# Setup matmul for the folded key and query weights, placement of the next batch's adjacency transposes in the first frame, and a semaphore clean-up

A Trainium2 kernel in raw Bass, reviewed for correctness before it was run.

## The reference

~~~python
import numpy as np
import jax
import jax.numpy as jnp
def _softmax(x, axis=-1):
    return jax.nn.softmax(x, axis=axis)
def _gelu(x):
    return jax.nn.gelu(x, approximate=True)
def _silu(x):
    return jax.nn.silu(x)
def _sigmoid(x):
    return jax.nn.sigmoid(x)
def _layernorm(x, axis=-1, eps=1e-05):
    m = jnp.mean(x, axis=axis, keepdims=True)
    v = jnp.var(x, axis=axis, keepdims=True)
    return (x - m) / jnp.sqrt(v + eps)
def _scatter_add(tgt, idx, src, axis=0):
    return tgt.at[idx].add(src)
def _segment_sum(src, seg, n):
    return jax.ops.segment_sum(src, seg, n)
kernel_name = 'mk_adj_preln_d2_adj_r2_b9fc50'
def setup_inputs(seed: int=0):
    np.random.seed(seed)
    _w = jnp.asarray
    def _rec_inputs():
        import jax
        import jax.numpy as jnp
        _gk = jax.random.key(seed)
        x = -0.0005207 + 1.001 * jax.random.normal(jax.random.fold_in(_gk, 1), (8, 1024, 128), jnp.float32)
        _a = jax.random.bernoulli(jax.random.fold_in(_gk, 2), 0.00390625, (8, 1024, 1024))
        _a = jnp.logical_or(_a, jnp.swapaxes(_a, -1, -2))
        _a = jnp.logical_or(_a, jnp.eye(1024, dtype=bool))
        _af = _a.astype(jnp.float32)
        adj = _af
        return (x, adj)
    x, adj = _rec_inputs()
    def _L0_gnn_setup():
        import jax, jax.numpy as jnp
        import numpy as np
        DIM = 128
        HEADS = 8
        BS = 8
        N = 512
        NEG = -1000000000.0
        key = jax.random.key(seed)
        ks = jax.random.split(key, 8)
        feats = jax.random.normal(ks[0], (BS, N, DIM), dtype=jnp.float32)
        adj_mat = (jax.random.uniform(ks[1], (BS, N, N)) < 0.1).astype(jnp.float32)
        s = 1.0 / np.sqrt(DIM)
        fc_w = jax.random.normal(ks[2], (DIM, DIM * HEADS), dtype=jnp.float32) * s
        fc_b = jnp.zeros((DIM * HEADS,), dtype=jnp.float32)
        q_w = jax.random.normal(ks[3], (DIM, 1), dtype=jnp.float32) * s
        q_b = jnp.zeros((1,), dtype=jnp.float32)
        k_w = jax.random.normal(ks[4], (DIM, 1), dtype=jnp.float32) * s
        k_b = jnp.zeros((1,), dtype=jnp.float32)
        fp_w = jax.random.normal(ks[5], (DIM * HEADS, DIM), dtype=jnp.float32) * (1.0 / np.sqrt(DIM * HEADS))
        fp_b = jnp.zeros((DIM,), dtype=jnp.float32)
        return {'feats': feats, 'adj_mat': adj_mat, 'fc_w': fc_w, 'fc_b': fc_b, 'q_w': q_w, 'q_b': q_b, 'k_w': k_w, 'k_b': k_b, 'fp_w': fp_w, 'fp_b': fp_b}
    _L0_gnn_all = _L0_gnn_setup()
    _L0_gnn_in = {k: v for k, v in _L0_gnn_all.items() if k in ('fc_w', 'fc_b', 'q_w', 'q_b', 'k_w', 'k_b', 'fp_w', 'fp_b')}
    del _L0_gnn_all
    def _L1_gnn_setup():
        import jax, jax.numpy as jnp
        import numpy as np
        from jax import lax
        DIM = 128
        EPS = 1e-05
        def _bn(h, g, b, m, v):
            scale = g / jnp.sqrt(v + EPS)
            return h * scale[None, :, None] + (b - m * scale)[None, :, None]
        def _conv1d(h, w, pad):
            return lax.conv_general_dilated(h, w, window_strides=(1,), padding=[(pad, pad)], dimension_numbers=('NCH', 'OIH', 'NCH'))
        key = jax.random.key(seed)
        ks = jax.random.split(key, 16)
        bs, n, d = (16, 1024, DIM)
        s = 0.05
        return {'x': jax.random.normal(ks[0], (bs, n, d), jnp.float32), 'mask': jnp.ones((bs, n, n), jnp.float32), 'w_se': jax.random.normal(ks[1], (3, d), jnp.float32) * s, 'b_se': jnp.zeros((3,), jnp.float32), 'conv1_w': jax.random.normal(ks[2], (d, d, 1), jnp.float32) * s, 'bn1_g': jnp.ones((d,), jnp.float32), 'bn1_b': jnp.zeros((d,), jnp.float32), 'bn1_m': jnp.zeros((d,), jnp.float32), 'bn1_v': jnp.ones((d,), jnp.float32), 'conv2_w': jax.random.normal(ks[3], (d, d, 17), jnp.float32) * s, 'bn2_g': jnp.ones((d,), jnp.float32), 'bn2_b': jnp.zeros((d,), jnp.float32), 'bn2_m': jnp.zeros((d,), jnp.float32), 'bn2_v': jnp.ones((d,), jnp.float32), 'w_msg': jax.random.normal(ks[4], (d, d), jnp.float32) * s, 'b_msg': jnp.zeros((d,), jnp.float32), 'w_ih': jax.random.normal(ks[5], (3 * d, 2 * d), jnp.float32) * s, 'b_ih': jnp.zeros((3 * d,), jnp.float32), 'w_hh': jax.random.normal(ks[6], (3 * d, d), jnp.float32) * s, 'b_hh': jnp.zeros((3 * d,), jnp.float32)}
    _L1_gnn_all = _L1_gnn_setup()
    _L1_gnn_in = {k: v for k, v in _L1_gnn_all.items() if k in ('w_se', 'b_se', 'conv1_w', 'bn1_g', 'bn1_b', 'bn1_m', 'bn1_v', 'conv2_w', 'bn2_g', 'bn2_b', 'bn2_m', 'bn2_v', 'w_msg', 'b_msg', 'w_ih', 'b_ih', 'w_hh', 'b_hh')}
    del _L1_gnn_all
    return {'x': x, 'adj': adj, 'L0_gnn_fc_w': _L0_gnn_in['fc_w'], 'L0_gnn_fc_b': _L0_gnn_in['fc_b'], 'L0_gnn_q_w': _L0_gnn_in['q_w'], 'L0_gnn_q_b': _L0_gnn_in['q_b'], 'L0_gnn_k_w': _L0_gnn_in['k_w'], 'L0_gnn_k_b': _L0_gnn_in['k_b'], 'L0_gnn_fp_w': _L0_gnn_in['fp_w'], 'L0_gnn_fp_b': _L0_gnn_in['fp_b'], 'L1_gnn_w_se': _L1_gnn_in['w_se'], 'L1_gnn_b_se': _L1_gnn_in['b_se'], 'L1_gnn_conv1_w': _L1_gnn_in['conv1_w'], 'L1_gnn_bn1_g': _L1_gnn_in['bn1_g'], 'L1_gnn_bn1_b': _L1_gnn_in['bn1_b'], 'L1_gnn_bn1_m': _L1_gnn_in['bn1_m'], 'L1_gnn_bn1_v': _L1_gnn_in['bn1_v'], 'L1_gnn_conv2_w': _L1_gnn_in['conv2_w'], 'L1_gnn_bn2_g': _L1_gnn_in['bn2_g'], 'L1_gnn_bn2_b': _L1_gnn_in['bn2_b'], 'L1_gnn_bn2_m': _L1_gnn_in['bn2_m'], 'L1_gnn_bn2_v': _L1_gnn_in['bn2_v'], 'L1_gnn_w_msg': _L1_gnn_in['w_msg'], 'L1_gnn_b_msg': _L1_gnn_in['b_msg'], 'L1_gnn_w_ih': _L1_gnn_in['w_ih'], 'L1_gnn_b_ih': _L1_gnn_in['b_ih'], 'L1_gnn_w_hh': _L1_gnn_in['w_hh'], 'L1_gnn_b_hh': _L1_gnn_in['b_hh']}
def reference(x, adj, L0_gnn_fc_w, L0_gnn_fc_b, L0_gnn_q_w, L0_gnn_q_b, L0_gnn_k_w, L0_gnn_k_b, L0_gnn_fp_w, L0_gnn_fp_b, L1_gnn_w_se, L1_gnn_b_se, L1_gnn_conv1_w, L1_gnn_bn1_g, L1_gnn_bn1_b, L1_gnn_bn1_m, L1_gnn_bn1_v, L1_gnn_conv2_w, L1_gnn_bn2_g, L1_gnn_bn2_b, L1_gnn_bn2_m, L1_gnn_bn2_v, L1_gnn_w_msg, L1_gnn_b_msg, L1_gnn_w_ih, L1_gnn_b_ih, L1_gnn_w_hh, L1_gnn_b_hh):
    import jax
    import jax.numpy as jnp
    def _L0_gnn_ref(feats, adj_mat, fc_w, fc_b, q_w, q_b, k_w, k_b, fp_w, fp_b):
        import jax, jax.numpy as jnp
        import numpy as np
        DIM = 128
        HEADS = 8
        BS = 8
        N = 512
        NEG = -1000000000.0
        bs, n, dim = feats.shape
        feat_proj = (feats @ fc_w + fc_b).reshape(bs, n, HEADS, dim).transpose(0, 2, 1, 3)
        q = feat_proj @ q_w + q_b
        k = feat_proj @ k_w + k_b
        logits = q + jnp.swapaxes(k, -1, -2)
        masked = logits + (1.0 - adj_mat[:, None]) * NEG
        masked = jax.nn.leaky_relu(masked, negative_slope=0.01)
        attn = jax.nn.softmax(masked, axis=-1)
        out = attn @ feat_proj
        out = out.transpose(0, 2, 1, 3).reshape(bs, n, HEADS * dim)
        out = out @ fp_w + fp_b + feats
        return jax.nn.sigmoid(out)
    def _L1_gnn_ref(x, mask, w_se, b_se, conv1_w, bn1_g, bn1_b, bn1_m, bn1_v, conv2_w, bn2_g, bn2_b, bn2_m, bn2_v, w_msg, b_msg, w_ih, b_ih, w_hh, b_hh):
        import jax, jax.numpy as jnp
        import numpy as np
        from jax import lax
        DIM = 128
        EPS = 1e-05
        def _bn(h, g, b, m, v):
            scale = g / jnp.sqrt(v + EPS)
            return h * scale[None, :, None] + (b - m * scale)[None, :, None]
        def _conv1d(h, w, pad):
            return lax.conv_general_dilated(h, w, window_strides=(1,), padding=[(pad, pad)], dimension_numbers=('NCH', 'OIH', 'NCH'))
        d = x.shape[-1]
        xc = jnp.transpose(x, (0, 2, 1))
        h = _bn(_conv1d(xc, conv1_w, 0), bn1_g, bn1_b, bn1_m, bn1_v)
        h = jax.nn.relu(h)
        h = _bn(_conv1d(h, conv2_w, 8), bn2_g, bn2_b, bn2_m, bn2_v)
        x_conv = jnp.transpose(jax.nn.relu(h + xc), (0, 2, 1))
        s = x @ w_se.T + b_se
        sq = jnp.sum(s * s, axis=-1)
        dist = sq[:, :, None] + sq[:, None, :] - 2.0 * jnp.einsum('bnd,bmd->bnm', s, s)
        A = jnp.exp(-dist) * mask
        msg = jax.nn.relu(x @ w_msg.T + b_msg)
        x_nmp = jnp.einsum('bnm,bmd->bnd', A, msg)
        x_in = jnp.concatenate([x_conv, x_nmp], axis=-1)
        gi = x_in @ w_ih.T + b_ih
        gh = x @ w_hh.T + b_hh
        gi_r, gi_z, gi_n = (gi[..., :d], gi[..., d:2 * d], gi[..., 2 * d:])
        gh_r, gh_z, gh_n = (gh[..., :d], gh[..., d:2 * d], gh[..., 2 * d:])
        r = jax.nn.sigmoid(gi_r + gh_r)
        z = jax.nn.sigmoid(gi_z + gh_z)
        nn_ = jnp.tanh(gi_n + r * gh_n)
        return (1.0 - z) * nn_ + z * x
    h = jnp.maximum(_layernorm(x, axis=-1), 0.0)
    x = x + _L0_gnn_ref(h, adj, L0_gnn_fc_w, L0_gnn_fc_b, L0_gnn_q_w, L0_gnn_q_b, L0_gnn_k_w, L0_gnn_k_b, L0_gnn_fp_w, L0_gnn_fp_b)
    h = jnp.maximum(_layernorm(x, axis=-1), 0.0)
    x = x + _L1_gnn_ref(h, adj, L1_gnn_w_se, L1_gnn_b_se, L1_gnn_conv1_w, L1_gnn_bn1_g, L1_gnn_bn1_b, L1_gnn_bn1_m, L1_gnn_bn1_v, L1_gnn_conv2_w, L1_gnn_bn2_g, L1_gnn_bn2_b, L1_gnn_bn2_m, L1_gnn_bn2_v, L1_gnn_w_msg, L1_gnn_b_msg, L1_gnn_w_ih, L1_gnn_b_ih, L1_gnn_w_hh, L1_gnn_b_hh)
    return x
_drawn_inputs = setup_inputs
def setup_inputs(seed=0):
    import zlib
    import numpy as np
    out = dict(_drawn_inputs(seed))
    spreads = {'L0_gnn_fc_b': (0.0, 0.47),
     'L0_gnn_fp_b': (0.0, 0.491),
     'L1_gnn_b_se': (0.0, 0.8),
     'L1_gnn_bn1_g': (1.0, 0.6),
     'L1_gnn_bn1_b': (0.0, 0.428),
     'L1_gnn_bn1_m': (0.0, 0.398),
     'L1_gnn_bn1_v': (1.0, 0.6),
     'L1_gnn_bn2_g': (1.0, 0.6),
     'L1_gnn_bn2_b': (0.0, 0.748),
     'L1_gnn_bn2_m': (0.0, 0.62),
     'L1_gnn_bn2_v': (1.0, 0.6),
     'L1_gnn_b_msg': (0.0, 0.1),
     'L1_gnn_b_ih': (0.0, 0.319),
     'L1_gnn_b_hh': (0.0, 0.492)}
    factors = {'L0_gnn_q_w': 8.0, 'L0_gnn_k_w': 4.163}
    for name, (base, spread) in spreads.items():
        noise = np.random.default_rng([zlib.crc32(name.encode()), seed]).standard_normal(out[name].shape)
        drawn = base * np.exp(spread * noise) if base else spread * noise
        out[name] = jnp.asarray(drawn.astype(out[name].dtype))
    for name, factor in factors.items():
        out[name] = (out[name] * factor).astype(out[name].dtype)
    return out
~~~

## The kernel before

This version passed the check below.

Parts that the change does not touch are left out, as marked.

~~~python
import math
from contextlib import ExitStack
import concourse.bass as bass
from concourse import mybir
F32 = mybir.dt.float32
F32R = mybir.dt.float32r
BF16 = mybir.dt.bfloat16
ALU = mybir.AluOpType
ACT = mybir.ActivationFunctionType
AX = mybir.AxisListType
P = 128
R_ROWS = 2
KERNS = 4
RING = 9
TAPS = 17
PAD = TAPS // 2
EPS = 1e-5
SLOPE = 0.01
HALF_C = math.exp(30.0)
HALF_SPAN = (1.0 - SLOPE) / 2
def wait(eng, sem, value):
    if isinstance(value, int) and value <= 0:
        return
    eng.wait_ge(sem, value)
def wait_apart(eng, sem, value, passed):
    eng.wait_ge(sem, value)
    eng.sem_inc(passed, 1)
def build(nc, x, adj, fc_w, fc_b, q_w, q_b, k_w, k_b, fp_w, fp_b, w_se, b_se, conv1_w, bn1_g, bn1_b, bn1_m,
          bn1_v, conv2_w, bn2_g, bn2_b, bn2_m, bn2_v, w_msg, b_msg, w_ih, b_ih, w_hh, b_hh, out, r_dram):
    B, N, D = x.shape
    H = fc_w.shape[1] // D
    T = N // P
    HALF = N // 2
    W = D + 1
    S = w_se.shape[0]
    LAST = B - 1
    assert D == P and H == 8 and T == 8 and HALF == 512 and B % 2 == 0
    AM_SPLIT = T // 2
    SCALED_BY_ACT = (0, 1, 2, 7)
    ROWS_PROD, ROWS_SQ_N, ROWS_SQ_M = (0, 4), (32, 2), (64, 2)
    DIST_ROWS = 64 + 2 * S
    assert 4 * S <= 32
    PER = (H + 1) * T
    HEAD_AT = [0, 8, 16, 24, 32, 48, 56, 64]
    KERNEL_AT = list(range(40, 48))
# ... lines 46 to 69 left out
    with ExitStack() as ctx:
        def sb(name, shape, dt=F32):
            return ctx.enter_context(nc.sbuf_tensor(name, shape, dt))
        def psum(name, shape):
            return ctx.enter_context(nc.psum_tensor(name, shape, F32))
        def sem(name):
            return ctx.enter_context(nc.semaphore(name))
# ... lines 77 to 180 left out
        BANKS = [(0, 3), (3, 6), (6, 8)]
        slot_o = o_ps[:, 0:2, :].rearrange("p c n -> p (c n)")
        def o_block(n):
            return o_ps[:, n // 3, (n % 3) * W:(n % 3 + 1) * W]
        consts_ready = sem("consts_ready")
        fc_loaded = sem("fc_loaded")
        w_loaded = sem("w_loaded")
        w_rest_loaded = sem("w_rest_loaded")
        w_late_loaded = sem("w_late_loaded")
        w_reps_ready = sem("w_reps_ready")
        setup_filled = sem("setup_filled")
        setup_copied = sem("setup_copied")
        taps_hi_ready = sem("taps_hi_ready")
        w_ih_split = sem("w_ih_split")
        taps_split = sem("taps_split")
        bias_ready = sem("bias_ready")
        bias_late_ready = sem("bias_late_ready")
        bn_step = sem("bn_step")
        passed = {e: sem(f"{e}_waits_passed") for e in ("sync", "pool", "vector")}
        x_loaded = sem("x_loaded")
        adj_cast = sem("adj_cast")
        ident_16_ready = sem("ident_16_ready")
        adj_turned = sem("adj_turned")
        adj_t_ready = sem("adj_t_ready")
        h0_turned = sem("h0_turned")
        h0_t_ready = sem("h0_t_ready")
        k_scored = sem("k_scored")
        k_ready = sem("k_ready")
        k_part_ready = sem("k_part_ready")
        k_part_turned = sem("k_part_turned")
        k_max_ready = sem("k_max_ready")
        k_diag_ready = sem("k_diag_ready")
        k_max_spread = sem("k_max_spread")
        k_shift_ready = sem("k_shift_ready")
# ... lines 215 to 274 left out
        ADJ_BANKS = [slot_b[:, 0:HALF].bitcast(BF16), slot_b[:, HALF:N].bitcast(BF16)]
        ADJ_TAPS = (6, 9, 12, 15)
# ... lines 277 to 303 left out
        TAP_JOBS = 3
        TAPS_PER_JOB = 8
        FIRST_COPIES, ALL_COPIES = 3, 5
        N_LOADS, N_REST_LOADS, N_LATE_LOADS = 3, 4, 29
        N_CONSTS = 11
        blk = ctx.enter_context(nc.Block())
        @blk.sync
        def _(sp):
            def load(dst, src):
                sp.dma_start(dst, src).then_inc(w_loaded, 16)
            def load_late(dst, src):
                sp.dma_start(dst, src).then_inc(w_late_loaded, 16)
            def col(v):
                return v.rearrange("(p a) -> p a", a=1)
            def row(v, cols):
                return v.rearrange("(a n) -> a n", a=1).to_broadcast([P, cols])
            def load_rest(dst, src):
                sp.dma_start(dst, src).then_inc(w_rest_loaded, 16)
            sp.dma_start(fc_raw, fc_w).then_inc(fc_loaded, 16)
            load(qk_raw[:, 0:1], q_w)
            load(qk_raw[:, 1:2], k_w)
            sp.dma_start(x_in[0][:, :, :], blocks(x, 0)).then_inc(x_loaded, 16)
            with nc.allow_non_contiguous_dma(reason="bias vectors of a few hundred numbers, once"):
                load(fcb_raw, fc_b.rearrange("(h k) -> k h", k=D))
            load_rest(qk_b[:, 0:1], row(q_b, 1))
            load_rest(qk_b[:, 1:2], row(k_b, 1))
            load_rest(fp_raw, fp_w.rearrange("(h k) d -> k h d", k=D))
            load_rest(b_out[:, :], row(fp_b, D))
            def late_loads():
                load_late(ih_raw, w_ih.rearrange("(g p) i -> p g i", p=P))
                load_late(hh_raw, w_hh.rearrange("(g p) i -> p g i", p=P))
                load_late(msg_raw, w_msg)
                load_late(conv1_raw, conv1_w.rearrange("o i k -> o (i k)"))
                load_late(conv2_raw, conv2_w)
                load_late(se_raw[0:S, :], w_se)
                for i, vec in enumerate((bn1_g, bn1_b, bn1_m, bn1_v, bn2_g, bn2_b, bn2_m, bn2_v)):
                    load_late(bn[:, i // 4, i % 4:i % 4 + 1], col(vec))
                load_late(b_msg_row[:, :], row(b_msg, D))
                with nc.allow_non_contiguous_dma(reason="bias vectors of a few hundred numbers, once"):
# ... lines 343 to 366 left out
        def _(pool):
            def load_adj(b, i):
                rows = adj[b].rearrange("(s t p) m -> s p t m", p=P, s=2)
                wait(pool, adj_turned, T * b + T // 2 * i)
                pool.dma_start(adj_rows[:, :, :], rows[i]).then_inc(adj_cast, 16)
            pool.memset(ident[:, :], 0.0).then_inc(consts_ready, 1)
            pool.memset(b_dist[:, :], 0.0).then_inc(consts_ready, 1)
            pool.memset(ones[:, :], 1.0).then_inc(consts_ready, 1)
            pool.memset(minus_half[:, :], -0.5).then_inc(consts_ready, 1)
            pool.memset(w_dist[:, :], 0.0).then_inc(consts_ready, 1)
# ... lines 377 to 380 left out
            pool.wait_ge(consts_ready, 7)
            pool.memset(b_dist[32:32 + 2 * S, 0:1], -1.0).then_inc(consts_ready, 1)
            pool.wait_ge(consts_ready, 8)
            pool.memset(b_dist[64:64 + 2 * S, 1:2], -1.0).then_inc(consts_ready, 1)
            pool.wait_ge(consts_ready, 9)
            pool.memset(dist_scale[0:32, 0:1], 2.0).then_inc(consts_ready, 1)
# ... lines 387 to 390 left out
            def rstd_batch_norms():
                pool.wait_ge(bn_step, 1)
                pool.tensor_tensor(bn_tmp[:, :, 1], bn_tmp[:, :, 0], minus_half[:, 0:2], ALU.pow).then_inc(bn_step, 1)
            def rstd(layer, b, part=None):
                s, span = ln[layer], block_span(part)
                wait_apart(pool, s["s_mv"], count(b, part), passed["pool"])
                pool.tensor_scalar(s["var"][:, span], s["mv"][:, span, 1], EPS, None, ALU.add).then_inc(s["s_var"], 1)
                pool.wait_ge(s["s_var"], count(b, part))
                pool.tensor_tensor(s["rstd"][:, span], s["var"][:, span], minus_half[:, span],
                                   ALU.pow).then_inc(s["s_rstd"], 1)
            def start_y(b):
                pool.wait_ge(ln[0]["s_out"], b + 1)
                wait(pool, y_tanh_ready, b)
                pool.tensor_tensor(y[:, :, :], h0[:, :, :], b_out[:, None, :].to_broadcast([P, T, D]),
                                   ALU.add).then_inc(y_ready, 1)
            rstd(0, 0)
            load_adj(0, 1)
# ... lines 408 to 417 left out
                    rstd(0, b + 1)
                    load_adj(b + 1, 1)
            frames(pool, frame)
            rstd(1, LAST, 0)
            rstd(1, LAST, 1)
        @blk.tensor
        def _(pe):
            pe.wait_ge(consts_ready, N_CONSTS)
            pe.wait_ge(fc_loaded, 16)
            for h in range(H):
                last = pe.transpose(block(slot_a, h), block(fc_raw, h), ident[:, :])
            last.then_inc(setup_filled, 1)
            pe.wait_ge(setup_copied, 1)
            pe.wait_ge(w_loaded, 16 * N_LOADS)
            pe.wait_ge(w_reps_ready, 3)
            for h in range(H):
                for i in range(2):
                    pe.matmul(bias_ps[:, i * H + h:i * H + h + 1], fc_t[:, h, :], qk_raw[:, 1 - i:2 - i], start=True,
                              stop=True)
            pe.matmul(bias_ps[:, 2 * H:3 * H], k_rep, fcb_raw, start=True, stop=True)
            last = pe.matmul(bias_ps[:, 3 * H:4 * H], q_rep, fcb_raw, start=True, stop=True)
            last.then_inc(setup_filled, 1)
            def turn_late_weights(h):
                if h == 1:
                    pe.wait_ge(w_late_loaded, 16 * N_LATE_LOADS)
                    for g in range(3):
                        for i in range(2):
                            pe.transpose(block(slot_a, 3 * i + g), block(ih_raw[:, g, :], i), ident[:, :])
                    pe.transpose(block(slot_a, 6), msg_raw, ident[:, :])
                    last = pe.transpose(block(slot_a, 7), conv1_raw, ident[:, :])
                elif h == 2:
                    pe.wait_ge(w_ih_split, 1)
                    for g in range(3):
                        pe.transpose(block(slot_a, g), hh_raw[:, g, :], ident[:, :])
                    last = pe.transpose(slot_a[:, 3 * P:3 * P + S], se_raw[0:S, :], ident[0:S, 0:S])
                else:
# ... lines 454 to 461 left out
            def turn_h0(b, after):
# ... lines 463 to 466 left out
                last.then_inc(h0_turned, 1)
            def turn_adj(b, k, bank, after=()):
                pe.wait_ge(adj_cast, 32 * b + 16 * (k // (T // 2) + 1))
                for a in after:
# ... lines 471 to 482 left out
            def turn_key_max(b):
                pe.wait_ge(k_part_ready, b + 1)
                pe.transpose(kt_ps, k_part[:, :], ident[:, :]).then_inc(k_part_turned, 1)
            def spread_key_max(b):
                pe.wait_ge(k_diag_ready, b + 1)
                pe.matmul(km_ps, ones[0:H, :], k_diag[:, :], start=True, stop=True).then_inc(k_max_spread, 1)
            def turn_r(b):
                pe.wait_ge(r_col_ready, b + 1)
                pe.matmul(rt_ps, r_col[:, :, :].rearrange("p h t -> p (h t)"), ident[:, :], start=True,
                          stop=True).then_inc(r_turned, 1)
            def head_values(b, parity, h, after):
                wait(pe, values_ready, H * b + h)
# ... lines 495 to 632 left out
            def frame(b, parity, prev, next_):
                L = b - 1
# ... lines 635 to 637 left out
                for h, following in steps(b, prev, next_):
                    scaled = (values_ready, H * b + h + 2)
                    side = {t: [] for t in range(T)}
                    if prev:
# ... lines 642 to 653 left out
                        elif h == 6:
                            side[2] = [lambda: gate_r(L, (conv2_shifted, 2 * L + 2))]
                            side[3] = [lambda: gate_h(scaled)]
                            side[5] = [lambda: gate_z((r_tanh_ready, b))]
                    if next_:
                        if h == 4:
                            side[3].append(lambda: turn_h0(b + 1, scaled))
                            side[6].append(lambda: key_scores(b + 1, 1 - parity))
                        elif h == 6 and not prev:
                            for k in range(T // 2, T):
                                side[k - 2].append(lambda k=k: turn_adj(b + 1, k, ADJ_BANKS[k % 2],
                                                                        [scaled] if k == T // 2 else []))
                        elif h == 5:
                            if not prev:
                                side[1].append(lambda: turn_key_max(b + 1))
                            side[2 if prev else 3].append(lambda: spread_key_max(b + 1))
                            for k in range(T // 2):
                                side[2 + k].append(lambda k=k: turn_adj(b + 1, k, ADJ_BANKS[k % 2],
                                                                        [scaled] if k == 0 else []))
                    if following:
                        fb, fh = following
                        after_b = []
                        if prev and h == 3:
                            after_b = [(conv_hi_ready, b)]
                        elif prev and h == 7:
                            after_b = [(gate_h_added, b)]
                        elif h == 7 and next_:
                            after_b = [(adj_t_ready, T * (b + 2))]
                        elif next_ and h == 5:
                            after_b = [(h0_t_ready, b + 2)]
                        elif next_ and h == 6 and prev:
                            after_b = [(adj_t_ready, T * (b + 2))]
                        elif next_ and h == 6:
# ... lines 687 to 715 left out
            L = LAST
# ... lines 717 to 736 left out
        def _(act):
            def copy(dst, src):
                return act.activation(dst, src, ACT.Copy)
            act.wait_ge(setup_filled, 1)
            copy(fc_t.rearrange("p h i -> p (h i)"), slot_a[:, :]).then_inc(setup_copied, 1)
            act.wait_ge(setup_filled, 2)
            copy(w_kq[:, :], bias_ps[:, 0:2 * H]).then_inc(setup_copied, 1)
            def copy_late_weights(h):
                act.wait_ge(setup_filled, 3 + h)
                if h == 2:
                    copy(w_ih_hi[:, :, :].rearrange("p i n -> p (i n)"), slot_a[:, 0:6 * P])
                    copy(w_msg_t[:, :], block(slot_a, 6))
                    last = copy(conv1_t[:, :], block(slot_a, 7))
                else:
                    act.wait_ge(consts_ready, N_CONSTS)
                    copy(w_hh_t[:, :], slot_a[:, 0:3 * P])
                    for row, copies in (ROWS_PROD, ROWS_SQ_N, ROWS_SQ_M):
                        for c in range(copies):
                            last = copy(w_dist[:, row + c * S:row + (c + 1) * S], slot_a[:, 3 * P:3 * P + S])
                last.then_inc(setup_copied, 1)
            def copy_h0_t(b, parity):
                act.wait_ge(h0_turned, b + 1)
                copy(h0_t[parity][:, :], slot_b[:, :]).then_inc(h0_t_ready, 1)
            def key_weights(b, parity):
                act.wait_ge(kq_shifted, b + 1)
                act.activation(p_col[parity][:, :, :], k_low[:, :, :], ACT.Exp, scale=HALF_SPAN).then_inc(p_half_ready, 1)
                act.activation(v_col[parity][:, :, :], k_low[:, :, :], ACT.Exp, scale=SLOPE)
                act.wait_ge(p_half_ready, b + 1)
                act.activation(p_col[parity][:, :, :], p_col[parity][:, :, :], ACT.Square, scale=HALF_C).then_inc(pv_ready, 1)
            def query_weights(b):
                act.activation(q_high[:, :, :], q_high[:, :, :], ACT.Exp, scale=-HALF_SPAN).then_inc(r_half_ready, 1)
                act.wait_ge(r_half_ready, b + 1)
                wait(act, r_turned, b)
                act.activation(r_col[:, :, :], q_high[:, :, :], ACT.Square, scale=HALF_C).then_inc(r_col_ready, 1)
            def copy_r(b):
                act.wait_ge(r_turned, b + 1)
                wait(act, r_stored, 16 * b)
                copy(r_turned_sb, rt_ps).then_inc(r_turned_read, 1)
            def store_r(b):
                act.wait_ge(r_turned_read, b + 1)
                for i in range(R_ROWS):
                    wait(act, r_loaded[i], 16 * (H // R_ROWS) * b)
                act.dma_start(r_dram.rearrange("h (t n) -> (h t) n", t=T), r_turned_sb).then_inc(r_stored, 16)
            def spread_r(b, h):
# ... lines 781 to 794 left out
            def scale_values(b, parity, h):
                act.wait_ge(z_ready, H * b + h + 1)
                if h == 0:
                    act.wait_ge(pv_ready, b + 1)
                copy(values[h % 2][:, :, D:W], v_col[parity][:, :, h:h + 1])
                for t in range(T):
# ... lines 801 to 803 left out
            def tanh_y(b, part=None):
                act.wait_ge(head_added, len(BANKS) * (H * b + H) - (1 if part == 0 else 0))
                wait(act, gru_ready, b)
                span = block_span(part)
                act.activation(y_tanh[:, span, :], y[:, span, :], ACT.Tanh, scale=0.5).then_inc(y_tanh_ready, 1)
            def copy_h1_t(b, part=None):
                act.wait_ge(h1_turned, count(b, part))
# ... lines 811 to 824 left out
            def conv_input(b):
# ... lines 826 to 828 left out
                act.activation(kern[2][:, :], slot_b[:, :], ACT.Relu, bias=bn_aff[:, 0, 1:2],
                               scale=bn_aff[:, 0, 0:1]).then_inc(conv_raw_ready, 1)
                wait(act, conv2_product, 2 * b)
                act.activation(conv_hi[:, PAD:PAD + N], slot_b[:, :], ACT.Relu, bias=bn_aff[:, 0, 1:2],
                               scale=bn_aff[:, 0, 0:1]).then_inc(conv_hi_ready, 1)
            def dist_hi_parts(b):
                act.wait_ge(s_read, b + 1)
# ... lines 836 to 838 left out
            def kernel_block(b, m, slot):
# ... lines 840 to 846 left out
                elif not (isinstance(b, int) and b == 0):
                    act.wait_ge(tile_filled, kernel_tile_pos(b - 1, T - KERNS + m) + 1)
                act.activation(kern[m % KERNS][:, :], slot[:, :], ACT.Exp).then_inc(kern_ready, 1)
            def copy_nmp(b, last_batch=False):
                act.wait_ge(tile_used, kernel_tile_pos(b, T - 1) + 1 if last_batch else used(b + 1, KERNEL_AT[-1]))
                copy(nmp_hi[:, :], slot_a[:, :]).then_inc(nmp_hi_ready, 1)
            def conv_shift(b, i, acc):
                act.wait_ge(conv2_product, 2 * b + i + 1)
                act.activation(half(x_conv, i), acc, ACT.Identity, bias=bn_aff[:, 1, 1:2],
                               scale=bn_aff[:, 1, 0:1]).then_inc(conv2_shifted, 1)
            def conv_hi_part(b, i):
                act.wait_ge(conv2_added, 2 * b + i + 1)
                wait(act, gate_n_product, b)
                act.activation(half(x_conv_hi, i), half(x_conv, i), ACT.Relu).then_inc(x_conv_hi_ready, 1)
            def gate_tanhs(b, slot=slot_a):
# ... lines 862 to 864 left out
                act.wait_ge(r_tanh_ready, b + 1)
                act.activation(gate_a[:, :], gate_a[:, :], ACT.Copy, scale=0.5, bias=0.5).then_inc(gate_r_ready, 1)
                act.wait_ge(gate_z_product, b + 1)
                wait(act, gru_turned, b)
                act.activation(z_gate[:, :], slot_a[:, :], ACT.Tanh, bias=b_gate[:, 1:2], scale=0.5)\
                   .then_inc(z_tanh_ready, 1)
            def new_state(b, part=None):
                act.wait_ge(gate_n_added, count(b, part))
                act.activation(columns(gate_a, part), columns(gate_a, part), ACT.Tanh,
                               bias=b_gate_in[:, 0, 2:3]).then_inc(n_ready, 1)
            for k in range(T // 2):
                copy_adj(0, 0, k, ADJ_BANKS_0[k % 2])
# ... lines 877 to 889 left out
            def frame(b, parity, prev, next_):
                L = b - 1
                if isinstance(b, int) and b == 1:
                    act.wait_ge(bias_late_ready, 3)
                for h, following in steps(b, prev, next_):
                    if prev:
# ... lines 896 to 949 left out
            L = LAST
# ... lines 951 to 968 left out
        def _(dve):
            dve.wait_ge(consts_ready, N_CONSTS)
            def moments(layer, b, src, part=None):
# ... lines 972 to 974 left out
                last.then_inc(s["s_stats"], 1)
                wait_apart(dve, s["s_stats"], count(b, part), passed["vector"])
                for t in block_range(part):
                    last = dve.bn_aggr(s["mv"][:, t, :], s["stats"][:, t, :])
# ... lines 979 to 990 left out
                wait(dve, y_ready, b)
                moments(0, b, x_in[parity])
                normalise(0, b, x_in[parity], h0)
            def keys(b):
                dve.wait_ge(k_scored, b + 1)
                wait(dve, pv_ready, b)
                dve.tensor_tensor(kq_sb[:, :, :], kq_ps, b_kq[:, None, :].to_broadcast([P, T, 2 * H]), ALU.add)\
                   .then_inc(k_ready, 1)
                dve.wait_ge(k_ready, b + 1)
                dve.tensor_reduce(k_part[:, :], kq_sb[:, :, 0:H].rearrange("p t h -> p h t"), AX.X, ALU.max)\
                   .then_inc(k_part_ready, 1)
            def key_max(b):
                dve.wait_ge(k_part_turned, b + 1)
                dve.tensor_reduce(k_max[:, :], kt_ps, AX.X, ALU.max).then_inc(k_max_ready, 1)
                dve.wait_ge(k_max_ready, b + 1)
                dve.tensor_scalar(k_diag[:, :], ident[0:H, 0:H], k_max[:, 0:1], None, ALU.mult).then_inc(k_diag_ready, 1)
            def key_shift(b):
                dve.wait_ge(k_max_spread, b + 1)
                dve.tensor_copy(k_shift[:, :], km_ps).then_inc(k_shift_ready, 1)
                dve.wait_ge(k_shift_ready, b + 1)
                wait(dve, r_turned, b)
                dve.tensor_tensor(q_high[:, :, :].rearrange("p h t -> p t h"), kq_sb[:, :, H:2 * H],
                                  k_shift[:, None, :].to_broadcast([P, T, H]), ALU.add).then_inc(q_shifted, 1)
                dve.tensor_tensor(k_low[:, :, :], kq_sb[:, :, 0:H], k_shift[:, None, :].to_broadcast([P, T, H]),
                                  ALU.subtract)
                dve.wait_ge(q_shifted, b + 1)
                dve.tensor_scalar(q_high[:, :, :], q_high[:, :, :], 0.0, None, ALU.max).then_inc(kq_shifted, 1)
            def scale_values(b, parity, h):
                dve.wait_ge(z_ready, H * b + h + 1)
                weights = v_col[parity][:, :, h:h + 1]
                dve.tensor_copy(values[h % 2][:, :, D:W], weights)
                dve.tensor_tensor(values[h % 2][:, :, 0:D], slot_b[:, :].rearrange("p (t d) -> p t d", t=T),
                                  weights.to_broadcast([P, T, D]), ALU.mult).then_inc(values_ready, 1)
            def score_tiles(b, parity, h):
                if h == 0:
                    dve.wait_ge(adj_t_ready, T * (b + 1))
                    dve.wait_ge(pv_ready, b + 1)
                dve.wait_ge(r_loaded[h % R_ROWS], 16 * (H // R_ROWS * b + h // R_ROWS + 1))
                for t in range(T):
# ... lines 1030 to 1033 left out
                    dve.scalar_tensor_tensor(out=ring[:, head_slot(b, h, t), :], in0=r_row[h % R_ROWS][:, :],
                                             scalar=p_col[parity][:, t, h:h + 1], in1=adj_t[parity][:, t, :],
                                             op0=ALU.max, op1=ALU.mult).then_inc(tile_filled, 1)
            def add_head(b, h):
                head = H * b + h
# ... lines 1039 to 1056 left out
            def first_output(b, parity, part=None):
# ... lines 1058 to 1060 left out
                dve.scalar_tensor_tensor(out=x1[:, span, :], in0=y_tanh[:, span, :], scalar=0.5,
                                         in1=x_in[parity][:, span, :], op0=ALU.mult,
                                         op1=ALU.add).then_inc(x1_half_ready, 1)
                dve.wait_ge(x1_half_ready, count(b, part))
                dve.tensor_scalar(x1[:, span, :], x1[:, span, :], 0.5, None, ALU.add).then_inc(x1_ready, 1)
                dve.wait_ge(x1_ready, count(b, part))
                moments(1, b, x1, part)
# ... lines 1068 to 1074 left out
            def split_conv_in(b):
# ... lines 1076 to 1078 left out
                dve.tensor_tensor(conv_lo[:, PAD:PAD + N], kern[2][:, :], conv_hi[:, PAD:PAD + N].bitcast(F32),
                                  ALU.subtract).then_inc(conv_lo_ready, 1)
            def messages(b):
                dve.wait_ge(msg_product, b + 1)
                dve.tensor_tensor(msg[:, :, :], slot_a[:, :].rearrange("p (t d) -> p t d", t=T),
                                  b_msg_row[:, None, :].to_broadcast([P, T, D]), ALU.add).then_inc(msg_added, 1)
                dve.wait_ge(msg_added, b + 1)
                dve.tensor_scalar(msg[:, :, :], msg[:, :, :], 0.0, None, ALU.max).then_inc(msg_ready, 1)
            def kernel_tile(b, parity, m):
# ... lines 1088 to 1092 left out
                dve.tensor_tensor(ring[:, kernel_slot(b, m), :], kern[m % KERNS][:, :], adj_t[parity][:, m, :],
                                  ALU.mult).then_inc(tile_filled, 1)
            def conv_add(b, i):
                dve.wait_ge(conv2_shifted, 2 * b + i + 1)
                dve.tensor_tensor(half(x_conv, i), half(x_conv, i), half(h1_t, i), ALU.add).then_inc(conv2_added, 1)
            def conv_lo_part(b, i):
                dve.wait_ge(x_conv_hi_ready, 2 * b + i + 1)
                dve.scalar_tensor_tensor(out=half(x_conv_lo, i), in0=half(x_conv, i), scalar=0.0,
                                         in1=half(x_conv_hi, i).bitcast(F32), op0=ALU.max,
                                         op1=ALU.subtract).then_inc(x_conv_ready, 1)
            def split_nmp(b):
                dve.wait_ge(nmp_hi_ready, b + 1)
                dve.tensor_tensor(nmp_lo[:, :], slot_a[:, :], nmp_hi[:, :].bitcast(F32),
                                  ALU.subtract).then_inc(nmp_ready, 1)
            def gate_hidden(b):
                dve.wait_ge(gate_r_ready, b + 1)
                dve.wait_ge(gate_h_product, b + 1)
                dve.scalar_tensor_tensor(out=gate_a[:, :], in0=slot_b[:, :], scalar=b_gate_in[:, 1, 2:3],
                                         in1=gate_a[:, :], op0=ALU.add, op1=ALU.mult).then_inc(gate_h_added, 1)
            def add_gate_n(b, slot=slot_a, part=None):
                dve.wait_ge(gate_h_added, b + 1)
                dve.wait_ge(gate_n_product, count(b, part))
                dve.tensor_tensor(columns(gate_a, part), columns(slot, part), columns(gate_a, part),
                                  ALU.add).then_inc(gate_n_added, 1)
            def gru(b, part=None):
                n, z, diff = columns(gate_a, part), columns(z_gate, part), columns(diff_t, part)
                dve.wait_ge(n_ready, count(b, part))
                dve.tensor_tensor(diff, columns(h1_t, part), n, ALU.subtract).then_inc(diff_ready, 1)
                dve.wait_ge(diff_ready, count(b, part))
                dve.scalar_tensor_tensor(out=z, in0=z, scalar=1.0, in1=diff, op0=ALU.add,
                                         op1=ALU.mult).then_inc(z_diff_ready, 1)
                dve.wait_ge(z_diff_ready, count(b, part))
                dve.scalar_tensor_tensor(out=z, in0=z, scalar=0.5, in1=n, op0=ALU.mult,
                                         op1=ALU.add).then_inc(gru_ready, 1)
            def add_out(b, part=None):
                span = block_span(part)
                dve.wait_ge(gru_turned, count(b, part))
                dve.tensor_tensor(out_sb[:, span, :], slot_a[:, :].rearrange("p (t d) -> p t d", t=T)[:, span, :],
                                  x1[:, span, :], ALU.add).then_inc(out_ready, 1)
            def late_biases():
                dve.wait_ge(w_late_loaded, 16 * N_LATE_LOADS)
                for part in (conv_hi, conv_lo):
                    for at in (0, PAD + N):
                        dve.tensor_scalar(part[:, at:at + PAD], ones[:, 0:PAD], 0.0, None, ALU.mult)
                dve.tensor_scalar(bn_tmp[:, :, 0], bn[:, :, 3], EPS, None, ALU.add).then_inc(bn_step, 1)
                dve.wait_ge(bn_step, 2)
                dve.tensor_tensor(bn_aff[:, :, 0], bn[:, :, 0], bn_tmp[:, :, 1], ALU.mult).then_inc(bn_step, 1)
                dve.wait_ge(bn_step, 3)
                dve.tensor_tensor(bn_tmp[:, :, 0], bn[:, :, 2], bn_aff[:, :, 0], ALU.mult).then_inc(bn_step, 1)
                dve.wait_ge(bn_step, 4)
                dve.tensor_tensor(bn_aff[:, :, 1], bn[:, :, 1], bn_tmp[:, :, 0], ALU.subtract).then_inc(bias_late_ready, 1)
                dve.tensor_tensor(b_gate[:, :], b_gate_in[:, 0, 0:2], b_gate_in[:, 1, 0:2], ALU.add).then_inc(bn_step, 1)
                dve.wait_ge(bn_step, 5)
                dve.tensor_scalar(b_gate[:, :], b_gate[:, :], 0.5, None, ALU.mult).then_inc(bias_late_ready, 1)
                dve.tensor_scalar(b_dist[0:32, 0:1], b_dist[0:32, 0:1], 2.0, None, ALU.mult).then_inc(bias_late_ready, 1)
                for i, rows in enumerate(((S, 3 * S), (64 + S, 64 + 2 * S), (2 * S, 4 * S), (32 + S, 32 + 2 * S))):
                    last = dve.tensor_reduce(lo_rows[:, i:i + 1], ident[:, rows[0]:rows[1]], AX.X, ALU.add)
                last.then_inc(bn_step, 1)
                dve.wait_ge(bn_step, 6)
                for i in range(2):
                    last = dve.tensor_tensor(minus_lo[:, i:i + 1], lo_rows[:, 2 * i:2 * i + 1],
                                             lo_rows[:, 2 * i + 1:2 * i + 2], ALU.add)
                last.then_inc(bn_step, 1)
                dve.wait_ge(bn_step, 7)
                dve.tensor_scalar(minus_lo[:, :], minus_lo[:, :], -1.0, None, ALU.mult).then_inc(bn_step, 1)
                dve.wait_ge(bn_step, 8)
            def split_w_ih():
                dve.wait_ge(setup_copied, FIRST_COPIES + 1)
                dve.tensor_tensor(w_ih_lo[:, :, :].rearrange("p i n -> p (i n)"), slot_a[:, 0:6 * P],
                                  w_ih_hi[:, :, :].rearrange("p i n -> p (i n)").bitcast(F32),
                                  ALU.subtract).then_inc(w_ih_split, 1)
            def split_taps(j):
                k0, k1 = TAPS_PER_JOB * j, min(TAPS_PER_JOB * (j + 1), TAPS)
                taps = slot_a[:, 0:(k1 - k0) * P].rearrange("p (k o) -> p k o", k=k1 - k0)
                dve.wait_ge(setup_filled, FIRST_COPIES + 4 + j)
                dve.tensor_copy(conv2_hi[:, k0:k1, :], taps).then_inc(taps_hi_ready, 1)
                dve.wait_ge(taps_hi_ready, j + 1)
                dve.tensor_tensor(conv2_lo[:, k0:k1, :], taps, conv2_hi[:, k0:k1, :].bitcast(F32),
                                  ALU.subtract).then_inc(taps_split, 1)
            dve.tensor_copy(ident_16[:, :], ident[:, :]).then_inc(ident_16_ready, 1)
            dve.wait_ge(x_loaded, 16)
            moments(0, 0, x_in[0])
            dve.wait_ge(w_loaded, 16 * N_LOADS)
            dve.tensor_scalar(q_rep, ones[:, :], qk_raw[:, 0:1], None, ALU.mult).then_inc(w_reps_ready, 1)
            dve.tensor_scalar(k_rep, ones[:, :], qk_raw[:, 1:2], None, ALU.mult).then_inc(w_reps_ready, 1)
            for h in range(H):
                last = dve.tensor_scalar(fcb_rep[:, h, :], ones[:, :], fcb_raw[:, h:h + 1], None, ALU.mult)
            last.then_inc(w_reps_ready, 1)
            normalise(0, 0, x_in[0], h0)
            dve.wait_ge(setup_copied, 2)
            dve.wait_ge(w_rest_loaded, 16 * N_REST_LOADS)
            dve.tensor_scalar(b_kq[:, 0:H], bias_ps[:, 2 * H:3 * H], qk_b[:, 1:2], None, ALU.add)
            dve.tensor_scalar(b_kq[:, H:2 * H], bias_ps[:, 3 * H:4 * H], qk_b[:, 0:1], None, ALU.add)\
                .then_inc(bias_ready, 1)
            dve.wait_ge(bias_ready, 1)
            keys(0)
            key_max(0)
            key_shift(0)
            dve.wait_ge(setup_filled, FIRST_COPIES + 1)
            dve.tensor_tensor(b_out[:, :], bout_ps, b_out[:, :], ALU.add).then_inc(bias_ready, 1)
            score_tiles(0, 0, 0)
            def frame(b, parity, prev, next_):
                L = b - 1
                if isinstance(b, int) and b == 1:
                    dve.wait_ge(bias_late_ready, 3)
                    dve.wait_ge(taps_split, TAP_JOBS)
                for h, following in steps(b, prev, next_):
# ... lines 1200 to 1263 left out
            L = LAST
# ... lines 1265 to 1286 left out
_INS = ["x", "adj", "L0_gnn_fc_w", "L0_gnn_fc_b", "L0_gnn_q_w", "L0_gnn_q_b", "L0_gnn_k_w", "L0_gnn_k_b",
# ... lines 1288 to 1291 left out
def kernel(**inputs):
# ... lines 1293 to 1298 left out
    for name in _INS:
        a = _np.ascontiguousarray(inputs[name])
        arrays[f"in_{name}_dram"] = a
        args.append(nc.dram_tensor(f"in_{name}_dram", a.shape, _mybir.dt.from_np(a.dtype), kind="ExternalInput").ap())
    shape = arrays["in_x_dram"].shape
    args.append(nc.dram_tensor("out_0_dram", shape, _mybir.dt.float32, kind="ExternalOutput").ap())
    heads = arrays["in_L0_gnn_fc_w_dram"].shape[1] // shape[2]
    args.append(nc.dram_tensor("query_weights_dram", (heads, shape[1]), _mybir.dt.float32, kind="Internal").ap())
# ... lines 1307 to 1310 left out
~~~

## The change

The setup folds `fc_w` with the key and query vectors. It now issues one two-column matmul per head instead of two one-column matmuls, with `qk_raw` loaded key first so that its columns match the order of `bias_ps`. In the first frame, which has no previous batch, the first four adjacency transposes of the next batch move two tiles later in head 5. By then the head values have been scaled out of `slot_b` and the adjacency load has had more time to land. An unneeded `sync` entry of `passed` is dropped and long lines are wrapped.

~~~diff
--- before.py
+++ after.py
@@ -195,9 +195,9 @@
         taps_split = sem("taps_split")
         bias_ready = sem("bias_ready")
         bias_late_ready = sem("bias_late_ready")
         bn_step = sem("bn_step")
-        passed = {e: sem(f"{e}_waits_passed") for e in ("sync", "pool", "vector")}
+        passed = {e: sem(f"{e}_waits_passed") for e in ("pool", "vector")}
         x_loaded = sem("x_loaded")
         adj_cast = sem("adj_cast")
         ident_16_ready = sem("ident_16_ready")
         adj_turned = sem("adj_turned")
@@ -319,10 +319,10 @@
                 return v.rearrange("(a n) -> a n", a=1).to_broadcast([P, cols])
             def load_rest(dst, src):
                 sp.dma_start(dst, src).then_inc(w_rest_loaded, 16)
             sp.dma_start(fc_raw, fc_w).then_inc(fc_loaded, 16)
-            load(qk_raw[:, 0:1], q_w)
-            load(qk_raw[:, 1:2], k_w)
+            load(qk_raw[:, 0:1], k_w)
+            load(qk_raw[:, 1:2], q_w)
             sp.dma_start(x_in[0][:, :, :], blocks(x, 0)).then_inc(x_loaded, 16)
             with nc.allow_non_contiguous_dma(reason="bias vectors of a few hundred numbers, once"):
                 load(fcb_raw, fc_b.rearrange("(h k) -> k h", k=D))
             load_rest(qk_b[:, 0:1], row(q_b, 1))
@@ -429,12 +429,11 @@
             last.then_inc(setup_filled, 1)
             pe.wait_ge(setup_copied, 1)
             pe.wait_ge(w_loaded, 16 * N_LOADS)
             pe.wait_ge(w_reps_ready, 3)
+            kq_cols = bias_ps[:, 0:2 * H].rearrange("p (i h) -> p h i", i=2)
             for h in range(H):
-                for i in range(2):
-                    pe.matmul(bias_ps[:, i * H + h:i * H + h + 1], fc_t[:, h, :], qk_raw[:, 1 - i:2 - i], start=True,
-                              stop=True)
+                pe.matmul(kq_cols[:, h, :], fc_t[:, h, :], qk_raw, start=True, stop=True)
             pe.matmul(bias_ps[:, 2 * H:3 * H], k_rep, fcb_raw, start=True, stop=True)
             last = pe.matmul(bias_ps[:, 3 * H:4 * H], q_rep, fcb_raw, start=True, stop=True)
             last.then_inc(setup_filled, 1)
             def turn_late_weights(h):
@@ -667,9 +666,9 @@
                             if not prev:
                                 side[1].append(lambda: turn_key_max(b + 1))
                             side[2 if prev else 3].append(lambda: spread_key_max(b + 1))
                             for k in range(T // 2):
-                                side[2 + k].append(lambda k=k: turn_adj(b + 1, k, ADJ_BANKS[k % 2],
+                                side[k + (2 if prev else 4)].append(lambda k=k: turn_adj(b + 1, k, ADJ_BANKS[k % 2],
                                                                         [scaled] if k == 0 else []))
                     if following:
                         fb, fh = following
                         after_b = []
@@ -758,12 +757,14 @@
                 act.wait_ge(h0_turned, b + 1)
                 copy(h0_t[parity][:, :], slot_b[:, :]).then_inc(h0_t_ready, 1)
             def key_weights(b, parity):
                 act.wait_ge(kq_shifted, b + 1)
-                act.activation(p_col[parity][:, :, :], k_low[:, :, :], ACT.Exp, scale=HALF_SPAN).then_inc(p_half_ready, 1)
+                act.activation(p_col[parity][:, :, :], k_low[:, :, :], ACT.Exp, scale=HALF_SPAN)\
+                   .then_inc(p_half_ready, 1)
                 act.activation(v_col[parity][:, :, :], k_low[:, :, :], ACT.Exp, scale=SLOPE)
                 act.wait_ge(p_half_ready, b + 1)
-                act.activation(p_col[parity][:, :, :], p_col[parity][:, :, :], ACT.Square, scale=HALF_C).then_inc(pv_ready, 1)
+                act.activation(p_col[parity][:, :, :], p_col[parity][:, :, :], ACT.Square, scale=HALF_C)\
+                   .then_inc(pv_ready, 1)
             def query_weights(b):
                 act.activation(q_high[:, :, :], q_high[:, :, :], ACT.Exp, scale=-HALF_SPAN).then_inc(r_half_ready, 1)
                 act.wait_ge(r_half_ready, b + 1)
                 wait(act, r_turned, b)
@@ -1002,9 +1003,10 @@
             def key_max(b):
                 dve.wait_ge(k_part_turned, b + 1)
                 dve.tensor_reduce(k_max[:, :], kt_ps, AX.X, ALU.max).then_inc(k_max_ready, 1)
                 dve.wait_ge(k_max_ready, b + 1)
-                dve.tensor_scalar(k_diag[:, :], ident[0:H, 0:H], k_max[:, 0:1], None, ALU.mult).then_inc(k_diag_ready, 1)
+                dve.tensor_scalar(k_diag[:, :], ident[0:H, 0:H], k_max[:, 0:1], None, ALU.mult)\
+                   .then_inc(k_diag_ready, 1)
             def key_shift(b):
                 dve.wait_ge(k_max_spread, b + 1)
                 dve.tensor_copy(k_shift[:, :], km_ps).then_inc(k_shift_ready, 1)
                 dve.wait_ge(k_shift_ready, b + 1)
@@ -1139,13 +1141,16 @@
                 dve.tensor_tensor(bn_aff[:, :, 0], bn[:, :, 0], bn_tmp[:, :, 1], ALU.mult).then_inc(bn_step, 1)
                 dve.wait_ge(bn_step, 3)
                 dve.tensor_tensor(bn_tmp[:, :, 0], bn[:, :, 2], bn_aff[:, :, 0], ALU.mult).then_inc(bn_step, 1)
                 dve.wait_ge(bn_step, 4)
-                dve.tensor_tensor(bn_aff[:, :, 1], bn[:, :, 1], bn_tmp[:, :, 0], ALU.subtract).then_inc(bias_late_ready, 1)
-                dve.tensor_tensor(b_gate[:, :], b_gate_in[:, 0, 0:2], b_gate_in[:, 1, 0:2], ALU.add).then_inc(bn_step, 1)
+                dve.tensor_tensor(bn_aff[:, :, 1], bn[:, :, 1], bn_tmp[:, :, 0], ALU.subtract)\
+                   .then_inc(bias_late_ready, 1)
+                dve.tensor_tensor(b_gate[:, :], b_gate_in[:, 0, 0:2], b_gate_in[:, 1, 0:2], ALU.add)\
+                   .then_inc(bn_step, 1)
                 dve.wait_ge(bn_step, 5)
                 dve.tensor_scalar(b_gate[:, :], b_gate[:, :], 0.5, None, ALU.mult).then_inc(bias_late_ready, 1)
-                dve.tensor_scalar(b_dist[0:32, 0:1], b_dist[0:32, 0:1], 2.0, None, ALU.mult).then_inc(bias_late_ready, 1)
+                dve.tensor_scalar(b_dist[0:32, 0:1], b_dist[0:32, 0:1], 2.0, None, ALU.mult)\
+                   .then_inc(bias_late_ready, 1)
                 for i, rows in enumerate(((S, 3 * S), (64 + S, 64 + 2 * S), (2 * S, 4 * S), (32 + S, 32 + 2 * S))):
                     last = dve.tensor_reduce(lo_rows[:, i:i + 1], ident[:, rows[0]:rows[1]], AX.X, ALU.add)
                 last.then_inc(bn_step, 1)
                 dve.wait_ge(bn_step, 6)
@@ -1172,10 +1177,10 @@
             dve.tensor_copy(ident_16[:, :], ident[:, :]).then_inc(ident_16_ready, 1)
             dve.wait_ge(x_loaded, 16)
             moments(0, 0, x_in[0])
             dve.wait_ge(w_loaded, 16 * N_LOADS)
-            dve.tensor_scalar(q_rep, ones[:, :], qk_raw[:, 0:1], None, ALU.mult).then_inc(w_reps_ready, 1)
-            dve.tensor_scalar(k_rep, ones[:, :], qk_raw[:, 1:2], None, ALU.mult).then_inc(w_reps_ready, 1)
+            dve.tensor_scalar(q_rep, ones[:, :], qk_raw[:, 1:2], None, ALU.mult).then_inc(w_reps_ready, 1)
+            dve.tensor_scalar(k_rep, ones[:, :], qk_raw[:, 0:1], None, ALU.mult).then_inc(w_reps_ready, 1)
             for h in range(H):
                 last = dve.tensor_scalar(fcb_rep[:, h, :], ones[:, :], fcb_raw[:, h:h + 1], None, ALU.mult)
             last.then_inc(w_reps_ready, 1)
             normalise(0, 0, x_in[0], h0)
~~~

## The check

The check is the build for the chip, then a run in the instruction-level simulator with its race detector on. The run must end, and the outputs must be finite and agree with the reference within bounds. The ways it can end:

A. it passes
B. a data race: two accesses to the same memory (SBUF, PSUM or DRAM) that nothing orders, a PSUM bank conflict among them
C. a semaphore race: a wait that different increments can meet, or an increment or clear that is not ordered with a wait and can change what the wait sees
D. deadlock or hang: instructions wait on each other for ever, whether the build finds the cycle, the simulator stops, or the run times out
E. NaN or inf turns up in an output or on the way
F. wrong values: finite, but they differ from the reference by more than the check allows
G. a read of memory that was never written or still holds another tile's data, or an access out of bounds
H. the build refuses the kernel: no space, an operand or instruction that the hardware rules do not allow, or a check of the builder such as low-precision accumulation
I. the chip stops the program with an error

## The review, before the run

**Column order.** `load(qk_raw[:, 0:1], k_w)` and `load(qk_raw[:, 1:2], q_w)` make column 0 the key.
- `bias_ps[:, 0:2 * H].rearrange("p (i h) -> p h i", i=2)` puts element (h, i) at column `i*H + h`. The key lands in 0..7 and the query in 8..15.
- The old code wrote `qk_raw[:, 1 - i:2 - i]` to `i*H + h`, with the query in column 0. That gives the same layout, so `w_kq` is unchanged.
- `q_rep` now reads column 1 and `k_rep` reads column 0, so columns 2H..4H keep their meaning.
- `qk_b` still holds the query bias first, and `b_kq[:, 0:H]` still adds `qk_b[:, 1:2]`. This is consistent.

**The matmul.** The stationary operand is `fc_t[:, h, :]`, 128x128. The moving operand is [128, 2] and the output is [128, 2] with a step of 8 fp32 words inside one bank.
- Every matmul has `start=True` and none accumulates. By the Trainium skill's PSUM page, a start clears written bits over the bank but leaves the data, so earlier columns survive as they did before.
- `pe.wait_ge(w_loaded, 16 * N_LOADS)` still covers three loads: two vectors and `fcb_raw`.
- `setup_filled` still rises once after the last matmul, and ACT reads `bias_ps` after `setup_filled >= 2`.
- `qk_raw` is passed bare. The declaration is not shown, but `fcb_raw` and `fc_raw` are used the same way and `qk_raw` is only ever indexed with two columns.

**Adjacency transposes.** Only `not prev` changes. The index `k + 4` for k = 0..3 gives sides 4..7, inside `range(T)` with T = 8. The lambda binds `k=k`.
- `slot_b` on the way in: k = 0 still carries `scaled`, which is `values_ready >= H*b + 7`. Head 6's values are therefore out of `slot_b` before the first transpose, and PE order covers k = 1.
- `slot_b` on the way out: the transposes still precede head 6 on the in-order PE. The hidden `elif next_ and h == 6` branch must wait for the four copies, as it had to before. The k = 4..7 transposes at head 6 sides 2..5 are later still.
- Counts: four `turn_adj` calls as before, in the same k order. `adj_turned`, `adj_cast` and `adj_t_ready` totals are untouched, and Pool's second-half load still follows `adj_turned >= T*(b+1) + 4`.

**Deadlock hunt.** Delaying the transposes delays ACT's copies. It matters only if PE, between sides 2 and 7 of head 5, needs work that ACT does after those copies.
- PE there needs head 5's tiles and `k_diag_ready`. The ring has 9 slots. Tile (5, t) reuses the slot of (4, t-1), so DVE fills head 5 one head ahead, without head 6's row.
- `k_diag_ready` comes from `key_max`, which needs `k_part_turned` from side 1.
- `spread_key_max` stays at side 3. It used to sit after k = 0 and before k = 1, so only something on ACT between copies 0 and 1 could close a cycle. That is unlikely.
- With `prev`, the spread already precedes k = 0, so no general dependency on the old order exists.

**Bank conflicts.** The two `slot_b` halves still alternate through `ADJ_BANKS[k % 2]`, with reuse guarded inside the unchanged `turn_adj`. The spread and the tiles that now run before k = 0 have their own waits.

**Semaphore removal.** The shown `wait_apart` calls use `passed["pool"]` and `passed["vector"]`. A remaining `passed["sync"]` in the unseen part of the sync block would be a KeyError at build.

**Numerics.** The products are the same and none are reordered. The remaining edits are line breaks before `.then_inc`, with every increment kept.

The place that deserves least trust is the moved transposes against ACT's hidden program order in head 5. Next is the hidden sync code.

A 88%, B 2%, C 1%, D 3%, E 0.5%, F 1%, G 0.5%, H 4%, I 0%.

Forecast: A

## The result

The version passed the check.

## Which parts matter

Each of these was run through the same check:

- the change without its part at lines 199 to 199 (from `passed = {e: sem(f"{e}_waits_passed") for e in ("sync", "pool", "vecto`) of the kernel before: passed the check
- the change without its part at lines 433 to 671 (from `for h in range(H):`) of the kernel before: gave wrong values ("output 0 (8, 1024, 128): relative error 7.258e-02 (under 2e-2 is asked for); farthest at (4, 362, 25): 2.302513360977173 for 3.138062000274658")
- the change without its part at lines 1143 to 1177 (from `dve.tensor_tensor(bn_aff[:, :, 1], bn[:, :, 1], bn_tmp[:, :, 0], ALU.s`) of the kernel before: passed the check

## Why

**Key and query columns.** Two things must agree: which vector each column of `qk_raw` holds, and where each product lands in `bias_ps`.
- The loads are now `load(qk_raw[:, 0:1], k_w)` and `load(qk_raw[:, 1:2], q_w)`.
- The view `bias_ps[:, 0:2 * H].rearrange("p (i h) -> p h i", i=2)` puts element (h, i) at column `i*H + h`. Keys fill 0..7 and queries 8..15, which is what the old loop produced from the old load order.
- Both printed readers of `qk_raw`, PE and DVE, wait for `w_loaded` at `16 * N_LOADS` = 48, the total of three loads. The swapped issue order is therefore invisible to them.

The run without lines 433 to 671 puts back `qk_raw[:, 1 - i:2 - i]` over the new loads. Query weights then land in columns 0..7 and key weights in 8..15, so the logit of a node pair (n, m) takes node n's key and node m's query instead of the reverse. That run gave a relative error of 7.258e-02 against 2e-2. It also put back the old transpose tiles, but those indices are in the kernel before, which passed, so the column order is the likely cause.

**`q_rep` and `k_rep`.** These lines were changed to follow the loads, yet the run without lines 1143 to 1177, which restores them, passed. The algebra explains it.
- Swapping them exchanges two constants per head between the key and query halves of `b_kq`.
- The key maximum is subtracted from the keys and added to the queries. In `k_low` the key constant cancels, and in `q_high` only the sum of both constants remains.

The edit keeps the names honest, but this check cannot tell it from the swapped form. The other edits in that part are line wraps.

**One bank, eight starting matmuls.** Each head's matmul has `start=True` and a stepped output of two columns in the same bank. The Trainium skill's PSUM page says that such a start clears written bits over the bank and leaves the data. No printed matmul accumulates onto these columns afterwards, so earlier columns survive. ACT copies `bias_ps` after `act.wait_ge(setup_filled, 2)`, raised by the last matmul of the in-order PE.

**Moved transposes.** Without a previous batch, k = 0..3 now sit at sides 4..7 of head 5.
- `side` has keys 0..7, so one tile later would have raised a KeyError at build (not run).
- k = 0 still waits for `scaled`, which is `values_ready >= H*b + 7`, so the values of heads 0..6 have left `slot_b`.
- k = 4..7 stay in head 6, so the order and number of `adj_turned` increments are unchanged, and Pool's wait in `load_adj` is still met.
- `spread_key_max` at side 3 now precedes all four. The passing run shows that this closes no cycle and races with nothing.

**The `sync` semaphore.** The full version and the run that keeps the entry both pass, so no executed line looks up `passed["sync"]`.

**Not settled.** No run isolates the moved transposes or the swapped loads, and no timing is shown. Undoing only the loads should swap keys and queries as above (not run).

## On a chip

The pass covers values and ordering in the simulator; nothing shown is a run on a chip. The PSUM page supports the two-column output with a start on every matmul, since only written bits are cleared, but it also warns that non-contiguous PSUM patterns slow matmuls. Whether one stepped matmul beats two single-column ones is therefore open.

## The review in hindsight

The forecast was right. The deciding step was the layout check: "element (h, i) at column `i*H + h`", compared with the old index `1 - i`. The run without lines 433 to 671 fits it, failing with wrong values when the matmul and the loads disagree.

One step was thinly supported, and one could have gone further. First, the review held the deadlock question open with "That is unlikely". Part of its support was "Tile (5, t) reuses the slot of (4, t-1)", which the printed code does not establish. `HEAD_AT` puts head 4 at 32 and head 5 at 48. If a slot is the position modulo `RING`, the earlier user of the slot is nine positions before 48 + t, at 39 + t, which is tile (4, 7) for t = 0 and a `KERNEL_AT` position for every later t. Whether the first frame uses those positions is not settled by the printed code. The better supported argument was the one beside it, though it concerns another kind of frame: with `prev`, the spread already precedes k = 0.

Second, the review said that with the `q_rep` and `k_rep` swap columns 2H..4H keep their meaning. That is right; it did not add that, by `key_shift`, only the sum of the two constants per head reaches the result. The run without that part passed, as this algebra predicts.

## What to carry to other kernels

When two operands packed in one tile change places, list every reader of that tile and compute the output column of each. Here a matmul left on the old order gave an error of 7.258e-02. Then ask whether the check can see each reader: constants that only enter as a sum can be swapped and still pass, so a pass does not show which of them is which. When one bank takes several starting matmuls, check that no accumulation in the same bank and quadrants is still open at a start, because a start clears the written bits there and leaves the data outside its own output.
